# A change to a kernel

A Trainium2 kernel in raw Bass. Each change is traced through the code before it is run; then its result is given, and at the end why.

## The inputs

From the reference program:

~~~python
kernel_name = 'mk_flamingo_gated_d2_seqx_r8_73eee4'
~~~

The reference program's inputs, by name, type and shape:

~~~text
x: float32 [4, 256, 512]
ctx_4096: float32 [4, 64, 512]
mask_1x1xSxS2_ff0: float32 [1, 1, 256, 64]
g_xattn: float32 [2]
g_ffn: float32 [2]
L0_xattn_Wq: float32 [512, 4096]
L0_xattn_Wk: float32 [512, 512]
L0_xattn_Wv: float32 [512, 512]
L0_xattn_Wo: float32 [4096, 512]
L0_ffn_Wg: float32 [1376, 512]
L0_ffn_Wu: float32 [1376, 512]
L0_ffn_Wd: float32 [512, 1376]
L0_ffn_ag: float32 [1376]
L0_ffn_au: float32 [1376]
L0_ffn_ad: float32 [512]
L1_xattn_q_proj_w: float32 [4096, 512]
L1_xattn_k_proj_w: float32 [1024, 512]
L1_xattn_v_proj_w: float32 [1024, 512]
L1_xattn_o_proj_w: float32 [512, 4096]
L1_xattn_q_norm_w: float32 [128]
L1_xattn_k_norm_w: float32 [128]
L1_ffn_W_gate: float16 [1792, 512]
L1_ffn_W_up: float16 [1792, 512]
L1_ffn_W_down: float16 [512, 1792]
~~~

## The kernel

This version passes the check below. Parts that the changes do not touch are left out, as marked.

~~~python
from contextlib import ExitStack
import concourse.bass as bass
from concourse import mybir
F32 = mybir.dt.float32
F32R = mybir.dt.float32r
F16 = mybir.dt.float16
ALU = mybir.AluOpType
ACT = mybir.ActivationFunctionType
AX_X = mybir.AxisListType.X
P = 128
BATCH, SEQ, DM = 4, 256, 512
CTX = 64
HD = 128
HEADS = 32
KV0, KV1 = 4, 8
KC = DM // P
NT = BATCH * SEQ // P
TB = SEQ // P
KVL0 = SEQ + CTX
SCALE = float(HD) ** -0.5
EPS = 1e-5
RING = 4
CHUNK = 1024
PAIRS0 = HEADS // KV0 // 2
UNITS0 = PAIRS0 * BATCH
QLEAD = 3
NCH0 = 3
GH1 = HEADS // KV1
F0, F0_PAD = 1376, 1408
F1 = 1792
NF0, NF1 = F0_PAD // P, F1 // P
def flamingo_two_layers(nc, x, ctxT, mask, g_xattn, g_ffn, wq0, wk0, wv0, wo0, wg0T, wu0T, wd0T,
                        ag, au, ad, wq1T, wk1T, wv1T, wo1T, qnorm, knorm, wg1T, wu1T, wd1T, out):
    ctx = ExitStack()
    def sem(name):
        return ctx.enter_context(nc.semaphore(name))
    def sb(stack, name, shape, dt=F32):
        return stack.enter_context(nc.sbuf_tensor(name, shape, dt))
    def f32(ap):
        return ap.bitcast(F32)
    with ctx:
        x_sb = sb(ctx, "x_sb", [P, NT, DM])
        xT_hi = sb(ctx, "xT_hi", [P, KC, NT * P], F32R)
        xT_lo = sb(ctx, "xT_lo", [P, KC, NT * P], F32R)
        cT_hi = sb(ctx, "cT_hi", [P, KC, BATCH * CTX], F32R)
        cT_lo = sb(ctx, "cT_lo", [P, KC, BATCH * CTX], F32R)
# ... lines 47 to 53 stand in the diff
        ln_rstd = sb(ctx, "ln_rstd", [P, NT])
        neg_half = sb(ctx, "neg_half", [P, NT])
        gates = sb(ctx, "gates", [P, 4])
        tg = sb(ctx, "tg", [P, 4])
        mask_sb = sb(ctx, "mask_sb", [P, TB, CTX])
        qn_w = sb(ctx, "qn_w", [P, 1])
        kn_w = sb(ctx, "kn_w", [P, 1])
# ... lines 61 to 66 stand in the diff
        wo_hi = sb(r0, "wo_hi", [P, 2, 2, DM], F32R)
        wo_lo = sb(r0, "wo_lo", [P, 2, 2, DM], F32R)
        wkv_hi = sb(r0, "wkv_hi", [P, 2, KC, HD], F32R)
        wkv_lo = sb(r0, "wkv_lo", [P, 2, KC, HD], F32R)
# ... lines 71 to 80 left out
        pT_lo = sb(r0, "pT_lo", [P, 2, 2 * SEQ], F32R)
        oT_hi = sb(r0, "oT_hi", [P, 2 * SEQ], F32R)
        oT_lo = sb(r0, "oT_lo", [P, 2 * SEQ], F32R)
        nmax = sb(r0, "nmax", [P, 4])
# ... lines 85 to 108 stand in the diff
        wo1_lo = sb(r1, "wo1_lo", [P, GH1, DM], F32R)
        wkv1_hi = sb(r1, "wkv1_hi", [P, 2, KC, HD], F32R)
        wkv1_lo = sb(r1, "wkv1_lo", [P, 2, KC, HD], F32R)
# ... lines 112 to 127 stand in the diff
        q_var = sb(r1, "q_var", [P, TB * GH1])
        q_rms = sb(r1, "q_rms", [P, TB * GH1])
        k_ss = sb(r1, "k_ss", [P, 2])
        k_var = sb(r1, "k_var", [P, 2])
# ... lines 132 to 136 left out
        def bank(name):
            return ctx.enter_context(nc.psum_tensor(name, [P, 512], F32))
        bank_ss = ctx.enter_context(nc.psum_tensor("bank_s", [P, 2, 512], F32))
        bank_s = [bank_ss[:, 0, :], bank_ss[:, 1, :]]
        bank_t = [bank("bank_t0"), bank("bank_t1"), bank("bank_t2")]
        bank_o = bank("bank_o")
        bank_a, bank_b = bank("bank_a"), bank("bank_b")
        t1_bank, w1_bank, o1_bank, kv1_bank = bank_t[0], bank_t[1], bank_t[2], bank_o
        ffn_g, ffn_u = [bank_s[0], bank_s[1]], [bank_o, bank_a]
        ffn_acc = [bank_t[0], bank_t[1], bank_t[2], bank_b]
        s_stage = [sem(f"stage_loaded{i}") for i in range(RING)]
# ... lines 148 to 154 stand in the diff
        s_half = sem("neg_half_ready")
        s_tg = sem("tg_ready")
        s_ksc = sem("kscale_ready")
        s_chi, s_clo = sem("ctx_hi"), sem("ctx_lo")
        l_stats, l_mv, l_var, l_rstd = sem("ln_stats_done"), sem("ln_mv_done"), sem("ln_var_done"), sem("ln_rstd_done")
        l_xn, l_tr, l_hi, l_lo = sem("ln_out_done"), sem("ln_transposed"), sem("ln_hi_done"), sem("ln_lo_done")
# ... lines 161 to 163 left out
        a_q, a_qhi, a_qlo = sem("a_q"), sem("a_q_hi"), sem("a_q_lo")
        a_s, a_max, a_exp = sem("a_scores"), sem("a_max"), sem("a_exp")
# ... lines 166 to 168 left out
        a_wo, a_acc = sem("a_wo"), sem("a_acc")
# ... lines 170 to 172 left out
        F = [{k: sem(f"f{n}_{k}") for k in ("gu_hi", "gu_lo", "wd_hi", "wd_lo", "gate", "up", "silu", "h",
# ... lines 174 to 184 left out
        b_o, b_acc = sem("b_out"), sem("b_acc")
# ... lines 186 to 221 left out
        NFS = (NF0, NF1)
# ... lines 223 to 227 left out
        ffn_at = [add_ffn(0, wg0T, wu0T, wd0T)]
# ... lines 229 to 241 left out
        for n, (dmas, _, _) in enumerate(stream):
            slot_sum[n % RING] += 16 * len(dmas)
            landed.append(slot_sum[n % RING])
        def chunk_wait(eng, k, per=0, it=0):
            eng.wait_ge(s_stage[k % RING], landed[k] + (it * (landed[k + per] - landed[k]) if per else 0))
        block = ctx.enter_context(nc.Block())
        def load_kv(sp, n, wk, wv, head):
# ... lines 249 to 252 left out
            for w, src in enumerate((wk, wv)):
                sp.dma_start(kv_stage[:, w, :, :], k_rows(src, head * HD, (head + 1) * HD)).then_inc(s_kvst, 16)
        @block.sync
        def _(sp):
            x_rows = x.rearrange("(t p) d -> t p d", p=P)
            for t in range(NT):
                sp.dma_start(x_sb[:, t, :], x_rows[t]).then_inc(s_x[t], 16)
            load_kv(sp, 0, wk0, wv0, 0)
            sp.dma_start(prob[:, :, 0:BATCH * CTX], ctxT.rearrange("(c p) n -> p c n", p=P)).then_inc(s_ctx, 16)
            for n in range(RING):
                for dst, src in stream[n][0]:
                    sp.dma_start(dst, src).then_inc(s_stage[n % RING], 16)
# ... lines 265 to 271 stand in the diff
                if n < l1_base and n % (2 * PAIRS0) == 4 and kv_n < KV0:
                    load_kv(sp, kv_n, wk0, wv0, kv_n)
                    kv_n += 1
                if n in [l1_base - RING] + [l1_base + 4 * j for j in range(1, KV1)]:
                    load_kv(sp, kv_n, wk1T, wv1T, kv_n - KV0)
                    kv_n += 1
# ... lines 278 to 341 stand in the diff
                passes = [(l_h, r_h), (l_h, r_l)] + ([(l_l, r_h)] if l_l else [])
                for n, (a, b) in enumerate(passes):
                    mm = pe.matmul(out_ap, a(c), b(c), start=first and c == chunks[0] and n == 0,
# ... lines 345 to 348 left out
        def pe_q(pe, g, blk, part):
            par, slot_, hh, half = (blk // 4) % 2, blk % 4, blk % 2, blk % 4 // 2
# ... lines 351 to 354 left out
            mm = project(pe, bank_a[:, :],
# ... lines 356 to 360 left out
        def pe_scores(pe, g, i, j):
# ... lines 362 to 369 left out
            for n, (q, kk) in enumerate(((qT_hi, k_hi), (qT_hi, k_lo), (qT_lo, k_hi))):
                mm = pe.matmul(bank_s[j % 2][:, 0:KVL0], q[:, s, q0:q0 + P], kk[:, b, :], start=n == 0, stop=n == 2)
# ... lines 372 to 426 left out
        def pe_v(pe, n):
            for q in range(4):
                mm = pe.transpose(v_bank[n][:, q * P:(q + 1) * P], vT[:, 4 * n + q, :], ident[:, :])
            mm.then_inc(a_v, 1)
        def pe_unit0(pe, g, i, last):
# ... lines 432 to 439 left out
                pe_q(pe, g, i + QLEAD, 0)
# ... lines 441 to 446 stand in the diff
                pe_scores(pe, g, i + 2, 0)
# ... lines 448 to 549 left out
        def ac_unit0(ac, g, i, last):
# ... lines 551 to 553 left out
            for c in range(NCH0):
                ac.wait_ge(a_t, per_g(3 * UNITS0, g) + 3 * i + c + 1)
                ac.activation(pT_hi[:, c, :], bank_t[c][:, :], ACT.Copy).then_inc(a_thi, 1)
# ... lines 557 to 560 left out
                if c == 2 and i == 4 and not last:
                    ac.wait_ge(a_k, per_g(3, g) + 3)
                    ac.wait_ge(a_vT, per_g(3, g) + 3)
# ... lines 564 to 569 stand in the diff
                for j in range(4):
# ... lines 571 to 601 left out
        def ve_norm(ve, g, i, first=False):
# ... lines 603 to 629 left out
        def ve_pT(ve, g, i, c):
            ve.wait_ge(a_thi, per_g(3 * UNITS0, g) + 3 * i + c + 1)
            if c < 2:
                ve.tensor_tensor(pT_lo[:, c, :], bank_t[c][:, :], f32(pT_hi[:, c, :]), ALU.subtract).then_inc(a_tlo, 1)
            else:
                ve.tensor_tensor(pT_hi[CTX:P, c, :], bank_t[c][CTX:P, :], f32(pT_hi[CTX:P, c, :]),
                                 ALU.subtract).then_inc(a_tlo, 1)
        def ve_unit0(ve, g, i, last):
# ... lines 638 to 640 left out
            ve_pT(ve, g, i, 1)
# ... lines 642 to 649 stand in the diff
            if blk:
                ve_q(ve, g, i + QLEAD)
            ve_add0(ve, g, i, 0)
            if ahead:
# ... lines 654 to 659 stand in the diff
                        ve_k(ve, g + 1, step)
# ... lines 661 to 694 left out
        def po_dup(po, g, i):
# ... lines 696 to 698 left out
            r = rinv[:, :].rearrange("p (j r n) -> p j r n", r=1, n=1).broadcast_to([P, 4, 2, CTX])
            po.tensor_tensor(probn[:, :, SEQ:NCH0 * P].rearrange("p j (r n) -> p j r n", r=2), src, r,
                             ALU.mult).then_inc(a_dup, 1)
# ... lines 702 to 707 stand in the diff
            if i % 4 == 2 and not (last and p + 2 >= PAIRS0):
# ... lines 709 to 711 left out
        def po_attn0(po):
# ... lines 713 to 716 left out
            for i in range(UNITS0):
                po_unit0(po, KV0 - 1, i, True)
# ... lines 719 to 731 stand in the diff
            pe.wait_ge(s["gu_lo" if n == 0 else "gu_hi"], m + 1)
            pe.wait_ge(s["h"], m + 1)
            for w, banks, done in ((0, ffn_g, s["gate"]), (1, ffn_u, s["up"])):
                def part(name):
                    return (lambda c: t[name][:, par, w, c, :]) if name in t else None
                project(pe, banks[par][:, :], (part("gu_hi"), part("gu_lo")),
                        (lambda c: xT_hi[:, c, half * 512:(half + 1) * 512],
                         lambda c: xT_lo[:, c, half * 512:(half + 1) * 512])).then_inc(done, 1)
        def pe_down(pe, n, m, ms):
            nf, t, s = NFS[n], ffn_t[n], F[n]
            par, f, half = ms % 2, ms % nf, ms // nf
            pe.wait_ge(s["h_lo"], m + 1)
            pe.wait_ge(s["wd_lo" if n == 0 else "wd_hi"], m + 1)
            passes = [("h_hi", "wd_hi"), ("h_lo", "wd_hi")] + ([("h_hi", "wd_lo")] if n == 0 else [])
            for q in range(4):
                if f == 0 and half == 1:
                    pe.wait_ge(s["x"], q + 1)
                for k, (h, w) in enumerate(passes):
                    mm = pe.matmul(ffn_acc[q][:, :], t[h][:, par, q * P:(q + 1) * P], t[w][:, par, :],
                                   start=f == 0 and k == 0, stop=f == nf - 1 and k == len(passes) - 1)
                if f == nf - 1:
# ... lines 753 to 765 stand in the diff
            t, s = ffn_t[n], F[n]
            k = ffn_at[n]["gu", ms]
            chunk_wait(ac, k, per, it)
            if ms >= 2:
                ac.wait_ge(s["up"], m - 1)
            ac.activation(t["gu_hi"][:, ms % 2], gu_view(slot(k) if n == 0 else slot16(k)),
                          ACT.Copy).then_inc(s["gu_hi"], 1)
        def ac_wd(ac, n, m, ms, it, per):
            nf, t, s = NFS[n], ffn_t[n], F[n]
            k = ffn_at[n]["wd", ms]
            chunk_wait(ac, k, per, it)
            if ms >= 2:
                half, f = divmod(ms - 2, nf)
                if f == nf - 1:
                    ac.wait_ge(s["acc"], 4 * (half + 1))
                else:
                    ac.wait_ge(s["down"], m - 1 - half)
            ac.activation(t["wd_hi"][:, ms % 2, :], (slot(k) if n == 0 else slot16(k))[:, 0:DM],
                          ACT.Copy).then_inc(s["wd_hi"], 1)
        def ac_silu(ac, n, m, ms):
            t, s = ffn_t[n], F[n]
            half = ms // NFS[n]
            ac.wait_ge(s["gate"], m + 1)
            scale = ag_sb[:, bass.ds(m - half * NFS[n], 1)] if n == 0 else 1.0
# ... lines 790 to 807 stand in the diff
                    ac_gu(ac, n, m + 3, ms + 3, it, per)
                if ms + 2 < total:
                    ac_wd(ac, n, m + 2, ms + 2, it, per)
            steps(ac, NFS[n], step)
        def ve_h(ve, n, m, ms):
            t, s = ffn_t[n], F[n]
            half, par = ms // NFS[n], ms % 2
            ve.wait_ge(s["up"], m + 1)
            ve.wait_ge(s["silu"], m + 1)
            if n == 0:
                ve.scalar_tensor_tensor(out=t["h"][:, par, :], in0=ffn_u[par][:, :],
                                        scalar=au_sb[:, bass.ds(m - half * NFS[n], 1)], in1=t["s"][:, par, :],
                                        op0=ALU.mult, op1=ALU.mult).then_inc(s["h"], 1)
            else:
                ve.tensor_tensor(t["h"][:, par, :], ffn_u[par][:, :], t["s"][:, par, :], ALU.mult).then_inc(s["h"], 1)
            ve.wait_ge(s["h_hi"], m + 1)
            ve.tensor_tensor(t["h_lo"][:, par, :], t["h"][:, par, :], f32(t["h_hi"][:, par, :]),
                             ALU.subtract).then_inc(s["h_lo"], 1)
        def ve_ffn_x(ve, n, half):
            t, s = ffn_t[n], F[n]
            for q in range(4):
                tile = 4 * half + q
                ve.wait_ge(s["acc"], tile + 1)
# ... lines 831 to 837 stand in the diff
                                     ALU.add).then_inc(s["x"], 1)
                else:
                    ve.scalar_tensor_tensor(out=x_sb[:, tile, :], in0=ffn_acc[q][:, :], scalar=tg[:, 3:4],
                                            in1=x_sb[:, tile, :], op0=ALU.mult, op1=ALU.add).then_inc(s["x"], 1)
        def ve_ffn(ve, n):
# ... lines 843 to 850 stand in the diff
        def po_gu(po, m, ms):
            t, s = ffn_t[0], F[0]
            po.wait_ge(s["gu_hi"], m + 1)
            split_lo(po, t["gu_lo"][:, ms % 2], gu_view(slot(ffn_at[0]["gu", ms])), t["gu_hi"][:, ms % 2], s["gu_lo"])
        def po_wd(po, m, ms):
            t, s = ffn_t[0], F[0]
# ... lines 857 to 876 stand in the diff
        def pe_q1(pe, j, i, part):
# ... lines 878 to 880 left out
            for hh in range(2):
                mm = project(pe, (bank_a, bank_b)[part][:, hh * SEQ:(hh + 1) * SEQ],
# ... lines 883 to 885 left out
            mm.then_inc(b_q, 1)
        def pe_s1(pe, j, i, part, first=False):
# ... lines 888 to 893 left out
            for h in (2 * part, 2 * part + 1):
                for c in range(TB):
                    at = place1(h, i) * 2 * CTX
                    for n, q in enumerate((q1T_hi, q1T_lo)):
                        mm = pe.matmul(bank_ss[:, c, at:at + 2 * CTX], q[:, h, c * P:(c + 1) * P],
# ... lines 899 to 939 left out
        def pe_krow(pe, g):
# ... lines 941 to 943 left out
            for c in range(2):
                mm = project(pe, kv1_bank[:, c * HD:(c + 1) * HD],
# ... lines 946 to 953 left out
        def pe_kT(pe, g):
            pe.wait_ge(b_kn, g + 1)
            pe.wait_ge(b_vlo, g * 2 + 2)
            for c in range(2):
                mm = pe.transpose(kv1_bank[:, c * P:(c + 1) * P], k_row[:, c, :], ident[:, :])
            mm.then_inc(b_kT, 1)
        def pe_unit1(pe, j, i, last):
# ... lines 961 to 970 left out
                pe_s1(pe, j, i + 1, 1)
# ... lines 972 to 977 stand in the diff
            if next2:
# ... lines 979 to 987 left out
            if not last and i < 2:
# ... lines 989 to 997 stand in the diff
            pe_s1(pe, 0, 0, 0, first=True)
# ... lines 999 to 1009 stand in the diff
                for i in range(UNITS1):
# ... lines 1011 to 1013 left out
        def ac_q1(ac, j, i, part):
            src = (bank_a, bank_b)[part][:, :].rearrange("p (h n) -> p h n", h=2)
            ac.wait_ge(b_q, j * (2 * UNITS1) + 2 * i + part + 1)
            ac.activation(q_sq[:, 2 * part:2 * part + 2, :], src, ACT.Square).then_inc(b_qsq, 1)
            ac.activation(q1T_hi[:, 2 * part:2 * part + 2, :], src, ACT.Copy).then_inc(b_qhi, 1)
# ... lines 1019 to 1069 left out
        def ac_unit1(ac, j, i, last):
            next1, next2 = not (last and i + 1 >= UNITS1), not (last and i + 2 >= UNITS1)
# ... lines 1072 to 1077 stand in the diff
                    ac_wkv(ac, j + (KV0 + 1), wkv1_hi, b_wkv_hi)
                if i == 1:
# ... lines 1080 to 1094 left out
            if next2:
                ac_q1(ac, j, i + 2, 1)
# ... lines 1097 to 1108 stand in the diff
            ac_wo1(ac, 0, 0, 0)
            ac_kv1(ac, 2, 0)
# ... lines 1111 to 1118 stand in the diff
                for i in range(UNITS1):
# ... lines 1120 to 1165 left out
        def ve_vw(ve, j, n, h):
            at = (j + 1) * 16 + (n - 2) * 8 + 2 * h
# ... lines 1168 to 1176 left out
        def ve_kv1(ve, job, g):
# ... lines 1178 to 1182 left out
            elif job == 1:
                ve.wait_ge(b_vhi, g * 2 + 2)
                for (dst, src), (hi, _) in zip(v1_copies(v1_lo, kv1_bank[:, 0:BATCH * CTX]),
                                               v1_copies(v1_hi, kv1_bank[:, 0:BATCH * CTX])):
                    ve.tensor_tensor(dst, src, f32(hi), ALU.subtract).then_inc(b_vlo, 1)
            else:
                ve.wait_ge(b_khi, g + 1)
                ve.scalar_tensor_tensor(out=k1[:, :, 1, :], in0=kv1_bank[:, 0:BATCH * CTX].rearrange("p (b n) -> p b n", b=BATCH),
                                        scalar=kscale[:, 0:1], in1=f32(k1[:, :, 0, :]), op0=ALU.mult,
                                        op1=ALU.subtract).then_inc(b_klo, 1)
        def ve_knorm(ve, g):
            ve.wait_ge(b_krms, g + 1)
            ve.tensor_tensor(k_row[:, :, :], k_row[:, :, :], wide(k_rms[:, :], HD), ALU.mult).then_inc(b_kn, 1)
# ... lines 1196 to 1207 stand in the diff
                ve_log_rms(ve, j, i + 1)
                ve_log_max(ve, j, i + 1)
# ... lines 1210 to 1214 left out
            if next2:
                ve_ss(ve, j, i + 2, 0)
# ... lines 1217 to 1222 stand in the diff
                ve_q1(ve, j, i + 2, 1)
            if not last and i < 2:
# ... lines 1225 to 1245 stand in the diff
                for i in range(UNITS1):
                    ve_unit1(ve, j, i, False)
            for i in range(UNITS1):
                ve_unit1(ve, KV1 - 1, i, True)
        def po_pow(po, out_ap, in_ap, done, wait, value):
            po.wait_ge(wait, value)
            po.tensor_tensor(out_ap, in_ap, neg_half[:, 0:in_ap.shape[1]], ALU.pow).then_inc(done, 1)
# ... lines 1253 to 1257 left out
        def po_norm1(po, j, i, first=False):
# ... lines 1259 to 1261 left out
            po.tensor_tensor(prob1n[:, :, :], prob1[:, :, :], wide(rinv1[:, :], CTX), ALU.mult).then_inc(b_norm, 1)
# ... lines 1263 to 1266 left out
        def po_wo1(po, j, n, part):
            po.wait_ge(b_wo_hi, (j + n) * 2 + part + 1)
            split_lo(po, wo1_lo[:, 2 * part:2 * part + 2, :],
                     slot(l1_chunk(n, "wo", part)).rearrange("p (h n) -> p h n", h=2),
# ... lines 1271 to 1276 stand in the diff
                if i == 0:
                    po_wkv(po, wkv1_hi, wkv1_lo, b_wkv_hi, b_wkv_lo, j + 2)
# ... lines 1279 to 1289 left out
            if i == 1 and not last:
# ... lines 1291 to 1302 stand in the diff
            with po.Fori(0, KV1 - 1) as j:
# ... lines 1304 to 1308 left out
        def _(po):
            po.memset(neg_half[:, :], -0.5).then_inc(s_half, 1)
            po.memset(ident[:, :], 0.0).then_inc(s_ident, 1)
            po.wait_ge(s_ident, 1)
            po.affine_select(out=ident[:, :], in_=ident[:, :], compare_op=ALU.not_equal, fill=1.0, base=0,
# ... lines 1314 to 1378 stand in the diff
           L1_ffn_W_down):
# ... lines 1380 to 1411 left out
~~~

## The check

Each version is built for the chip and then run in the instruction-level simulator with its race detector on. The run must end, and the outputs must be finite and agree with the reference within bounds. A version can fail by a data race, a semaphore race, a deadlock, NaN or inf, wrong values, a read of memory that it has not written, or a refusal by the build. The simulator fills memory that was never written with NaN and refuses most reads of bytes that still belong to an earlier tile.

## Change 1, to the kernel above

~~~diff
--- before.py
+++ after.py
@@ -47,7 +47,7 @@
         ident = sb(ctx, "ident", [P, P])
         stage = sb(ctx, "stage", [P, RING, CHUNK])
         kv_stage = sb(ctx, "kv_stage", [P, 2, KC, HD])
-        ln_out = sb(ctx, "ln_out", [P, 2, DM])
+        ln_out = sb(ctx, "ln_out", [P, 4, DM])
         ln_stats = sb(ctx, "ln_stats", [P, NT, 6])
         ln_mv = sb(ctx, "ln_mv", [P, NT, 2])
         ln_var = sb(ctx, "ln_var", [P, NT])
@@ -61,6 +61,8 @@
         kscale = sb(ctx, "kscale", [P, 1])
         ag_sb = sb(ctx, "ag_sb", [P, NF0])
         au_sb = sb(ctx, "au_sb", [P, NF0])
+        ad_row = sb(ctx, "ad_row", [P, DM])
+        tgad = sb(ctx, "tgad", [P, DM])
         r0 = ExitStack()
         wq_hi = sb(r0, "wq_hi", [P, 2, KC, 2 * HD], F32R)
         wq_lo = sb(r0, "wq_lo", [P, 2, KC, 2 * HD], F32R)
@@ -85,24 +87,34 @@
         rsum = sb(r0, "rsum", [P, 4])
         rinv = sb(r0, "rinv", [P, 4])
         r0.close()
-        def ffn_buffers(n, parts):
+        def ffn_buffers(n, parts, behind=0):
             r = ExitStack()
+            if behind:
+                sb(r, f"ffn{n}_behind", [P, behind])
             t = {}
             for part in parts:
                 t["gu_" + part] = sb(r, f"gu{n}_{part}", [P, 2, 2, KC, P], F32R)
+            for part in parts:
                 t["wd_" + part] = sb(r, f"wd{n}_{part}", [P, 2, DM], F32R)
             t["s"] = sb(r, f"silu{n}", [P, 2, 2 * SEQ])
             t["h"] = sb(r, f"h{n}", [P, 2, 2 * SEQ])
             t["h_hi"] = sb(r, f"h{n}_hi", [P, 2, 2 * SEQ], F32R)
             t["h_lo"] = sb(r, f"h{n}_lo", [P, 2, 2 * SEQ], F32R)
             if n == 0:
-                t["ad"] = sb(r, "ad_row", [P, DM])
-                t["tgad"] = sb(r, "tgad", [P, DM])
                 t["scaled"] = sb(r, "scaled", [P, 2, DM])
             r.close()
             return t
-        ffn_t = [ffn_buffers(0, ("hi", "lo")), ffn_buffers(1, ("hi",))]
+        VW, Q1, L1 = 8 * DM, GH1 * SEQ, TB * GH1 * CTX
+        ffn_t = [ffn_buffers(0, ("hi", "lo")), ffn_buffers(1, ("hi",), behind=2 * VW + 3 * Q1 + 3 * L1)]
         r1 = ExitStack()
+        vw_hi = sb(r1, "vw_hi", [P, 2, 2, 2, DM], F32R)
+        vw_lo = sb(r1, "vw_lo", [P, 2, 2, 2, DM], F32R)
+        q1T_hi = sb(r1, "q1T_hi", [P, GH1, SEQ], F32R)
+        q1T_lo = sb(r1, "q1T_lo", [P, GH1, SEQ], F32R)
+        q_sq = sb(r1, "q_sq", [P, GH1, SEQ])
+        logit = sb(r1, "logit", [P, TB * GH1, CTX])
+        prob1 = sb(r1, "prob1", [P, TB * GH1, CTX])
+        prob1n = sb(r1, "prob1n", [P, TB * GH1, CTX])
         wq1_hi = sb(r1, "wq1_hi", [P, 2, KC, 2 * HD], F32R)
         wq1_lo = sb(r1, "wq1_lo", [P, 2, KC, 2 * HD], F32R)
         wo1_hi = sb(r1, "wo1_hi", [P, GH1, DM], F32R)
@@ -112,16 +124,8 @@
         k1 = sb(r1, "k1", [P, BATCH, 2, CTX], F32R)
         v1_hi = sb(r1, "v1_hi", [P, 2, 3, CTX], F32R)
         v1_lo = sb(r1, "v1_lo", [P, 2, 3, CTX], F32R)
-        vw_hi = sb(r1, "vw_hi", [P, 2, 2, 2, DM], F32R)
-        vw_lo = sb(r1, "vw_lo", [P, 2, 2, 2, DM], F32R)
         k_row = sb(r1, "k_row", [P, 2, HD])
         k_sq = sb(r1, "k_sq", [P, 2, HD])
-        q1T_hi = sb(r1, "q1T_hi", [P, GH1, SEQ], F32R)
-        q1T_lo = sb(r1, "q1T_lo", [P, GH1, SEQ], F32R)
-        q_sq = sb(r1, "q_sq", [P, GH1, SEQ])
-        logit = sb(r1, "logit", [P, TB * GH1, CTX])
-        prob1 = sb(r1, "prob1", [P, TB * GH1, CTX])
-        prob1n = sb(r1, "prob1n", [P, TB * GH1, CTX])
         p1T_hi = sb(r1, "p1T_hi", [P, 2, SEQ], F32R)
         p1T_lo = sb(r1, "p1T_lo", [P, 2, SEQ], F32R)
         q_ss = sb(r1, "q_ss", [P, TB, GH1])
@@ -148,7 +152,6 @@
         s_x = [sem(f"x_loaded{i}") for i in range(NT)]
         s_ctx = sem("ctx_loaded")
         s_small = sem("small_loaded")
-        s_ad = sem("ad_loaded")
         s_kvst = sem("kv_stage_loaded")
         s_out = sem("out_stored")
         s_ident = sem("ident_ready")
@@ -265,7 +268,8 @@
             for dst, src in ((gates[:, 0:2], g_xattn.rearrange("(a n) -> a n", a=1).broadcast_to([P, 2])),
                              (gates[:, 2:4], g_ffn.rearrange("(a n) -> a n", a=1).broadcast_to([P, 2])),
                              (mask_sb[:, :, :], mask.rearrange("(c p) n -> p c n", p=P)),
-                             (qn_w[:, :], qnorm), (kn_w[:, :], knorm), (ag_sb[:, :], ag), (au_sb[:, :], au)):
+                             (qn_w[:, :], qnorm), (kn_w[:, :], knorm), (ag_sb[:, :], ag), (au_sb[:, :], au),
+                             (ad_row[:, :], ad.rearrange("(a n) -> a n", a=1).broadcast_to([P, DM]))):
                 sp.dma_start(dst, src).then_inc(s_small, 16)
             kv_n = 1
             for n in range(RING, len(stream)):
@@ -278,64 +282,56 @@
                 sp.wait_ge(stream[n - RING][1], stream[n - RING][2])
                 for dst, src in stream[n][0]:
                     sp.dma_start(dst, src).then_inc(s_stage[n % RING], 16)
-                if n == ffn_at[0]["gu", 2]:
-                    sp.wait_ge(a_acc, 2 * KV0 * UNITS0 + 2)
-                    sp.dma_start(ffn_t[0]["ad"][:, :],
-                                 ad.rearrange("(a n) -> a n", a=1).broadcast_to([P, DM])).then_inc(s_ad, 16)
             o_rows = out.rearrange("(t p) d -> t p d", p=P)
             for t in range(NT):
                 sp.wait_ge(F[1]["x"], t + 1)
                 sp.dma_start(o_rows[t], x_sb[:, t, :]).then_inc(s_out, 16)
             sp.wait_ge(s_out, 16 * NT)
-        def ln_vector(ve, k, x_ready):
-            n0 = NT * k
-            for t in range(NT):
+        def ve_ln_stats(ve, k, b, x_ready):
+            for t in (2 * b, 2 * b + 1):
                 x_ready(t)
                 ve.bn_stats(ln_stats[:, t, :], x_sb[:, t, :]).then_inc(l_stats, 1)
-                if t >= 1:
-                    ve.wait_ge(l_stats, n0 + t)
-                    ve.bn_aggr(ln_mv[:, t - 1, :], ln_stats[:, t - 1, :]).then_inc(l_mv, 1)
-                if t == NT // 2 + 1:
-                    ln_eps(ve, k, 0)
-            ve.wait_ge(l_stats, n0 + NT)
-            ve.bn_aggr(ln_mv[:, NT - 1, :], ln_stats[:, NT - 1, :]).then_inc(l_mv, 1)
-            ln_eps(ve, k, 1)
-            for t in range(NT + 1):
-                if t < NT:
-                    if t % (NT // 2) == 0:
-                        ve.wait_ge(l_rstd, 2 * k + t // (NT // 2) + 1)
-                    if t >= 2:
-                        ve.wait_ge(l_tr, n0 + t - 1)
-                    ve.tensor_scalar(ln_out[:, t % 2, :], x_sb[:, t, :], ln_mv[:, t, 0:1], ln_rstd[:, t:t + 1],
-                                     ALU.subtract, ALU.mult).then_inc(l_xn, 1)
-                if t >= 1:
-                    ve.wait_ge(l_hi, n0 + t)
-                    ve.tensor_tensor(xT_lo[:, :, (t - 1) * P:t * P],
-                                     bank_t[(t - 1) % 2][:, :].rearrange("p (c n) -> p c n", c=KC),
-                                     f32(xT_hi[:, :, (t - 1) * P:t * P]), ALU.subtract).then_inc(l_lo, 1)
-        def ln_eps(ve, k, half):
-            a, b = half * NT // 2, (half + 1) * NT // 2
-            ve.wait_ge(l_mv, NT * k + b)
-            ve.tensor_scalar(ln_var[:, a:b], ln_mv[:, a:b, 1], EPS, None, ALU.add).then_inc(l_var, 1)
-        def ln_gpsimd(po, k):
-            for half in range(2):
-                a, b = half * NT // 2, (half + 1) * NT // 2
-                po.wait_ge(l_var, 2 * k + half + 1)
-                po.tensor_tensor(ln_rstd[:, a:b], ln_var[:, a:b], neg_half[:, a:b], ALU.pow).then_inc(l_rstd, 1)
-        def ln_tensor(pe, k):
-            for t in range(NT):
+            for t in (2 * b, 2 * b + 1):
+                ve.wait_ge(l_stats, NT * k + t + 1)
+                ve.bn_aggr(ln_mv[:, t, :], ln_stats[:, t, :]).then_inc(l_mv, 1)
+            ve.wait_ge(l_mv, NT * k + 2 * b + 2)
+            ve.tensor_scalar(ln_var[:, 2 * b:2 * b + 2], ln_mv[:, 2 * b:2 * b + 2, 1], EPS, None,
+                             ALU.add).then_inc(l_var, 1)
+        def po_ln(po, k, b):
+            po.wait_ge(l_var, BATCH * k + b + 1)
+            po.tensor_tensor(ln_rstd[:, 2 * b:2 * b + 2], ln_var[:, 2 * b:2 * b + 2], neg_half[:, 0:2],
+                             ALU.pow).then_inc(l_rstd, 1)
+        def ve_ln_norm(ve, k, b):
+            ve.wait_ge(l_rstd, BATCH * k + b + 1)
+            if BATCH * k + b >= 2:
+                ve.wait_ge(l_tr, NT * k + 2 * b - 2)
+            for t in (2 * b, 2 * b + 1):
+                ve.tensor_scalar(ln_out[:, t % 4, :], x_sb[:, t, :], ln_mv[:, t, 0:1], ln_rstd[:, t:t + 1],
+                                 ALU.subtract, ALU.mult).then_inc(l_xn, 1)
+        def pe_ln(pe, k, b, banks):
+            for t in (2 * b, 2 * b + 1):
                 pe.wait_ge(l_xn, NT * k + t + 1)
-                if t >= 2:
-                    pe.wait_ge(l_lo, NT * k + t - 1)
                 for c in range(KC):
-                    mm = pe.transpose(bank_t[t % 2][:, c * P:(c + 1) * P], ln_out[:, t % 2, c * P:(c + 1) * P],
-                                      ident[:, :])
+                    mm = pe.transpose(banks[t % 2][:, c * P:(c + 1) * P], ln_out[:, t % 4, c * P:(c + 1) * P], ident[:, :])
                 mm.then_inc(l_tr, 1)
-        def ln_scalar(ac, k):
-            for t in range(NT):
+        def ac_ln(ac, k, b, banks):
+            for t in (2 * b, 2 * b + 1):
                 ac.wait_ge(l_tr, NT * k + t + 1)
-                ac.activation(xT_hi[:, :, t * P:(t + 1) * P],
-                              bank_t[t % 2][:, :].rearrange("p (c n) -> p c n", c=KC), ACT.Copy).then_inc(l_hi, 1)
+                ac.activation(xT_hi[:, :, t * P:(t + 1) * P], banks[t % 2][:, :].rearrange("p (c n) -> p c n", c=KC),
+                              ACT.Copy).then_inc(l_hi, 1)
+        def ve_ln_lo(ve, k, b, banks):
+            for t in (2 * b, 2 * b + 1):
+                ve.wait_ge(l_hi, NT * k + t + 1)
+                ve.tensor_tensor(xT_lo[:, :, t * P:(t + 1) * P], banks[t % 2][:, :].rearrange("p (c n) -> p c n", c=KC),
+                                 f32(xT_hi[:, :, t * P:(t + 1) * P]), ALU.subtract).then_inc(l_lo, 1)
+        ln0_banks = ((bank_t[0], bank_t[1]), (bank_s[0], bank_s[1]))
+        ln1_banks = (bank_s[0], bank_s[1])
+        ln2_banks = (bank_t[1], bank_t[2])
+        ln3_banks = (bank_a, bank_b)
+        x_after = (lambda eng, t: eng.wait_ge(s_x[t], 16),
+                   lambda eng, t: eng.wait_ge(a_acc, 2 * KV0 * BATCH * PAIRS0 + 2 - NT + t + 1),
+                   lambda eng, t: eng.wait_ge(F[0]["x"], t + 1),
+                   lambda eng, t: eng.wait_ge(b_acc, 1 + 2 * BATCH * KV1 - NT + t + 1))
         def project(pe, out_ap, lhs, rhs, chunks=range(KC), first=True, last=True):
             (l_h, l_l), (r_h, r_l) = lhs, rhs
             for c in chunks:
@@ -441,6 +437,12 @@
             if i == 14 and not last:
                 pe.wait_ge(a_klo, per_g(3, g) + 6)
             pe_pv(pe, g, i)
+            if last and i >= 14:
+                if i == 14:
+                    pe.wait_ge(a_exp, 4 * KV0 * UNITS0 + 2)
+                else:
+                    pe.wait_ge(l_lo, NT + 2)
+                pe_ln(pe, 1, i - 14, ln1_banks)
             if blk:
                 pe_q(pe, g, i + QLEAD, 1)
             if ahead:
@@ -564,6 +566,13 @@
                     ac_wkv(ac, g + 1, wkv_hi, a_wkv_hi)
             ac.wait_ge(a_pv, per_g(UNITS0, g) + i + 1)
             ac.activation(oT_hi[:, :], bank_o[:, :], ACT.Copy).then_inc(a_ohi, 1)
+            if last and i == 13:
+                ac.wait_ge(a_q, KV0 * UNITS0)
+                ac_gu(ac, 0, 0, 0, 0, 0)
+            if last and i >= 14:
+                ac_ln(ac, 1, i - 14, ln1_banks)
+                if i == 14:
+                    ac_gu(ac, 0, 1, 1, 0, 0)
             if blk:
                 ac_q(ac, g, i + QLEAD)
             if ahead:
@@ -642,8 +651,12 @@
             ve_pT(ve, g, i, 2)
             if not (last and i == UNITS0 - 1):
                 ve_norm(ve, g, i + 1)
+            if last and i >= 14:
+                ve_ln_norm(ve, 1, i - 14)
             ve.wait_ge(a_ohi, per_g(UNITS0, g) + i + 1)
             ve.tensor_tensor(oT_lo[:, :], bank_o[:, :], f32(oT_hi[:, :]), ALU.subtract).then_inc(a_olo, 1)
+            if last and i >= 14:
+                ve_ln_lo(ve, 1, i - 14, ln1_banks)
             if ahead:
                 ve_max(ve, g, i + 2, 0)
                 ve_max(ve, g, i + 2, 1)
@@ -654,6 +667,8 @@
                 ve_max(ve, g, i + 2, 2)
                 ve_max(ve, g, i + 2, 3)
             ve_add0(ve, g, i, 1)
+            if last and i in (13, 14):
+                ve_ln_stats(ve, 1, i - 13, lambda t: x_after[1](ve, t))
             if not last:
                 if i == 13:
                     for step in range(3):
@@ -702,6 +717,9 @@
         def po_unit0(po, g, i, last):
             if not (last and i == UNITS0 - 1):
                 po_dup(po, g, i + 1)
+            if last and i >= 14:
+                po_ln(po, 1, i - 14)
+                po_gu(po, i - 14, i - 14)
             p = i // 4
             if i % 4 == 1 and not (last and p + 1 >= PAIRS0):
                 po_wo(po, g, p + 1)
@@ -719,13 +737,21 @@
         def steps(eng, nf, step):
             for half in range(2):
                 first, end = half * nf, (half + 1) * nf
-                step(first, first, 0, 0)
-                rounds = (min(end - 2, 2 * nf - 4) - first) // 2
+                for m in range(first, first + 3):
+                    step(m, m, 0, 0)
+                rounds = (min(end - 2, 2 * nf - 4) - first - 2) // 2
                 with eng.Fori(0, rounds) as it:
-                    for s in range(1, 3):
+                    for s in range(3, 5):
                         step(it * 2 + (first + s), first + s, it, RING)
-                for m in range(first + 2 * rounds + 1, end):
+                for m in range(first + 2 * rounds + 3, end):
                     step(m, m, 0, 0)
+        def ffn_ln(n, m):
+            plan = [(2 * n + 1, 2), (2 * n + 1, 3), None] + ([(2, 0), (2, 1), None] if n == 0 else [])
+            at = [0, 1, 2] + [NFS[n], NFS[n] + 1, NFS[n] + 2] * (n == 0)
+            if not isinstance(m, int) or m not in at:
+                return None, None
+            p = at.index(m)
+            return plan[p], plan[p - 1] if p else None
         def pe_gu(pe, n, m, ms):
             t, s = ffn_t[n], F[n]
             par, half = ms % 2, ms // NFS[n]
@@ -753,13 +779,22 @@
                     mm.then_inc(s["acc"], 1)
             if f != nf - 1:
                 mm.then_inc(s["down"], 1)
-        def pe_ffn(pe, n, k):
+        def pe_ffn(pe, n, x_done):
+            k = 2 * n + 1
             pe.wait_ge(l_lo, NT * k + NT // 2)
             pe_gu(pe, n, 0, 0)
-            pe.wait_ge(l_lo, NT * k + NT)
             def step(m, ms, it, per):
+                _, finish = ffn_ln(n, m)
+                _, before = ffn_ln(n, m - 1)
+                if before:
+                    pe.wait_ge(l_lo, NT * before[0] + 2 * before[1] + 2)
                 if ms + 1 < 2 * NFS[n]:
                     pe_gu(pe, n, m + 1, ms + 1)
+                if finish:
+                    pe.wait_ge(F[n]["h_lo"], m + 1)
+                    pe_ln(pe, *finish, (ffn_g[m % 2], ffn_u[m % 2]))
+                if isinstance(m, int) and m == 0:
+                    x_done(pe)
                 pe_down(pe, n, m, ms)
             steps(pe, NFS[n], step)
         def ac_gu(ac, n, m, ms, it, per):
@@ -790,18 +825,17 @@
             ac.activation(t["s"][:, ms % 2, :], ffn_g[ms % 2][:, :], ACT.Silu, scale=scale).then_inc(s["silu"], 1)
             ac.wait_ge(s["h"], m + 3)
             ac.activation(t["h_hi"][:, ms % 2, :], t["h"][:, ms % 2, :], ACT.Copy).then_inc(s["h_hi"], 1)
-        def ac_ffn(ac, n, k, before):
+        def ac_ffn(ac, n, x_done):
             total = 2 * NFS[n]
-            ac.sem_inc(F[n]["h"], 2)
-            before()
-            ac_gu(ac, n, 0, 0, 0, 0)
-            ln_scalar(ac, k)
-            ac_gu(ac, n, 1, 1, 0, 0)
+            x_done(ac)
             ac_wd(ac, n, 0, 0, 0, 0)
             ac_silu(ac, n, 0, 0)
             ac_gu(ac, n, 2, 2, 0, 0)
             ac_wd(ac, n, 1, 1, 0, 0)
             def step(m, ms, it, per):
+                _, finish = ffn_ln(n, m)
+                if finish:
+                    ac_ln(ac, *finish, (ffn_g[m % 2], ffn_u[m % 2]))
                 if ms + 1 < total:
                     ac_silu(ac, n, m + 1, ms + 1)
                 if ms + 3 < total:
@@ -831,7 +865,7 @@
                 if n == 0:
                     if tile >= 2:
                         ve.wait_ge(s["x"], tile - 1)
-                    ve.tensor_tensor(t["scaled"][:, q % 2, :], ffn_acc[q][:, :], t["tgad"][:, :],
+                    ve.tensor_tensor(t["scaled"][:, q % 2, :], ffn_acc[q][:, :], tgad[:, :],
                                      ALU.mult).then_inc(s["scaled"], 1)
                     ve.wait_ge(s["scaled"], tile + 1)
                     ve.tensor_tensor(x_sb[:, tile, :], x_sb[:, tile, :], t["scaled"][:, q % 2, :],
@@ -843,8 +877,14 @@
             nf = NFS[n]
             ve_h(ve, n, 0, 0)
             def step(m, ms, it, per):
+                begin, finish = ffn_ln(n, m)
+                if finish:
+                    ve_ln_lo(ve, *finish, (ffn_g[m % 2], ffn_u[m % 2]))
                 if ms + 1 < 2 * nf:
                     ve_h(ve, n, m + 1, ms + 1)
+                if begin:
+                    ve_ln_stats(ve, *begin, lambda t: x_after[begin[0]](ve, t))
+                    ve_ln_norm(ve, *begin)
                 if ms % nf == nf - 1:
                     ve_ffn_x(ve, n, ms // nf)
             steps(ve, nf, step)
@@ -857,20 +897,25 @@
             po.wait_ge(s["wd_hi"], m + 1)
             split_lo(po, t["wd_lo"][:, ms % 2, :], slot(ffn_at[0]["wd", ms])[:, 0:DM], t["wd_hi"][:, ms % 2, :],
                      s["wd_lo"])
-        def po_ffn0(po):
-            total = 2 * NF0
-            po_gu(po, 0, 0)
-            ln_gpsimd(po, 1)
-            po_gu(po, 1, 1)
-            po_wd(po, 0, 0)
-            po_gu(po, 2, 2)
-            po_wd(po, 1, 1)
+        def po_ffn(po, n):
+            total = 2 * NFS[n]
+            if n == 0:
+                po_wd(po, 0, 0)
+                po_gu(po, 2, 2)
+                po_wd(po, 1, 1)
             def step(m, ms, it, per):
-                if ms + 3 < total:
+                if n == 0 and ms + 3 < total:
                     po_gu(po, m + 3, ms + 3)
-                if ms + 2 < total:
+                if n == 0 and ms + 2 < total:
                     po_wd(po, m + 2, ms + 2)
-            steps(po, NF0, step)
+                begin, _ = ffn_ln(n, m)
+                if begin:
+                    po_ln(po, *begin)
+            if n == 0:
+                steps(po, NFS[n], step)
+            else:
+                for m in range(2):
+                    step(m, m, 0, 0)
         UNITS1 = BATCH
         def place1(h, i):
             return h ^ (i % 2)
@@ -972,6 +1017,10 @@
             if next2:
                 pe_vw(pe, j, i // 2 + 1, i % 2 * 2)
             pe_o1(pe, j, i, 0)
+            if last and i >= 2:
+                if i == 3:
+                    pe.wait_ge(l_lo, 3 * NT + 2)
+                pe_ln(pe, 3, i - 2, ln3_banks)
             if i == 2 and not last:
                 pe.wait_ge(b_ss, j * (2 * UNITS1) + 2 * i + 4)
                 pe_kT(pe, j + 1)
@@ -989,9 +1038,10 @@
                 pe.wait_ge(b_ss, j * (2 * UNITS1) + 2 * i + 5)
                 (pe_krow, pe_v1)[i](pe, j + 1)
         def pe_attn1(pe):
-            pe.wait_ge(l_lo, 2 * NT + NT)
+            pe.wait_ge(F[0]["h"], 2 * NF0 + 2)
             pe_krow(pe, 0)
             pe_q1(pe, 0, 0, 0)
+            pe.wait_ge(F[0]["x"], NT)
             pe_q1(pe, 0, 0, 1)
             pe_v1(pe, 0)
             pe_kT(pe, 0)
@@ -999,11 +1049,15 @@
             pe_s1(pe, 0, 0, 1)
             pe_sqT(pe, 0, 0, 0)
             pe_q1(pe, 0, 1, 0)
+            pe_ln(pe, 2, 2, ln2_banks)
             pe.wait_ge(b_ss, 1)
             pe_sqT(pe, 0, 0, 1)
             pe_q1(pe, 0, 1, 1)
             pe.wait_ge(b_ss, 2)
             pe_sqT(pe, 0, 1, 0)
+            pe.wait_ge(l_lo, 2 * NT + 6)
+            pe_ln(pe, 2, 3, ln2_banks)
+            pe.wait_ge(l_lo, 3 * NT)
             for h in range(GH1):
                 pe_vw(pe, -1, 2, h)
             with pe.Fori(0, KV1 - 1) as j:
@@ -1072,6 +1126,9 @@
             ac_p1T(ac, j, i)
             if next1:
                 ac_cross(ac, j, i + 1)
+            if last and i >= 2:
+                ac_gu(ac, 1, i - 2, i - 2, 0, 0)
+                ac_ln(ac, 3, i - 2, ln3_banks)
             if not last:
                 if i == 0:
                     ac.wait_ge(b_v, j + 1)
@@ -1097,12 +1154,11 @@
             if not last and i < 2:
                 ac_kv1(ac, i, j + 1)
         def ac_attn1(ac):
-            ac.wait_ge(F[0]["x"], NT)
             ac_wkv(ac, KV0, wkv1_hi, b_wkv_hi)
             ac_wq1(ac, 0, 0, 0)
             ac_wq1(ac, 0, 0, 1)
-            ln_scalar(ac, 2)
             ac_kv1(ac, 0, 0)
+            ac.wait_ge(F[0]["x"], NT)
             ac_q1(ac, 0, 0, 0)
             ac_q1(ac, 0, 0, 1)
             ac_kv1(ac, 1, 0)
@@ -1111,8 +1167,10 @@
             ac_wo1(ac, 0, 0, 1)
             ac_cross(ac, 0, 0)
             ac_q1(ac, 0, 1, 0)
+            ac_ln(ac, 2, 2, ln2_banks)
             ac_q1(ac, 0, 1, 1)
             ac_exp1(ac, 0, 0)
+            ac_ln(ac, 2, 3, ln2_banks)
             for h in range(GH1):
                 ac_vw(ac, -1, 2, h)
             with ac.Fori(0, KV1 - 1) as j:
@@ -1196,12 +1254,16 @@
         def ve_unit1(ve, j, i, last):
             next1, next2 = not (last and i + 1 >= UNITS1), not (last and i + 2 >= UNITS1)
             ve_p1T(ve, j, i)
+            if last and i >= 2:
+                ve_ln_norm(ve, 3, i - 2)
             if next1:
                 ve_ss(ve, j, i + 1, 1)
                 ve_log_add(ve, j, i + 1)
             if next2:
                 ve_vw(ve, j, i // 2 + 1, i % 2 * 2)
             ve_add1(ve, j, i, 0)
+            if last and i >= 2:
+                ve_ln_lo(ve, 3, i - 2, ln3_banks)
             if i == 2 and not last:
                 ve_kv1(ve, 2, j + 1)
             if next1:
@@ -1217,6 +1279,8 @@
             ve_add1(ve, j, i, 1)
             if next2:
                 ve_vw(ve, j, i // 2 + 1, i % 2 * 2 + 1)
+            if last and i in (1, 2):
+                ve_ln_stats(ve, 3, i - 1, lambda t: x_after[3](ve, t))
             if i == 1 and not last:
                 ve_knorm(ve, j + 1)
             if next2:
@@ -1225,21 +1289,27 @@
                 ve_kv1(ve, i, j + 1)
         def ve_attn1(ve):
             ve_kv1(ve, 0, 0)
+            ve_ln_stats(ve, 2, 2, lambda t: x_after[2](ve, t))
             ve_q1(ve, 0, 0, 0)
             ve_knorm(ve, 0)
             ve_q1(ve, 0, 0, 1)
             ve_kv1(ve, 1, 0)
             ve_kv1(ve, 2, 0)
+            ve_ln_norm(ve, 2, 2)
             ve_log_add(ve, 0, 0)
             ve_ss(ve, 0, 0, 0)
             ve_q1(ve, 0, 1, 0)
+            ve_ln_lo(ve, 2, 2, ln2_banks)
             ve_ss(ve, 0, 0, 1)
+            ve_ln_stats(ve, 2, 3, lambda t: x_after[2](ve, t))
             ve_log_rms(ve, 0, 0)
             ve_log_max(ve, 0, 0)
             ve_log_sub(ve, 0, 0)
             ve_q1(ve, 0, 1, 1)
             ve_ss(ve, 0, 1, 0)
+            ve_ln_norm(ve, 2, 3)
             ve_rec1(ve, 0, 0)
+            ve_ln_lo(ve, 2, 3, ln2_banks)
             for h in range(GH1):
                 ve_vw(ve, -1, 2, h)
             with ve.Fori(0, KV1 - 1) as j:
@@ -1271,6 +1341,8 @@
                      wo1_hi[:, 2 * part:2 * part + 2, :], b_wo_lo)
         def po_unit1(po, j, i, last):
             next1 = not (last and i + 1 >= UNITS1)
+            if last and i >= 2:
+                po_ln(po, 3, i - 2)
             if next1:
                 po_pow(po, q_rms[:, :], q_var[:, :], b_rms, b_var, j * UNITS1 + i + 2)
             if not last:
@@ -1291,12 +1363,13 @@
                 po_wq1(po, j, 1, 0)
         def po_attn1(po):
             po_wkv(po, wkv1_hi, wkv1_lo, b_wkv_hi, b_wkv_lo, 1)
-            ln_gpsimd(po, 2)
             po_wq1(po, 0, 0, 0)
             po_wq1(po, 0, 0, 1)
             po_pow(po, k_rms[:, :], k_var[:, :], b_krms, b_kvar, 1)
+            po_ln(po, 2, 2)
             po_wo1(po, 0, 0, 0)
             po_pow(po, q_rms[:, :], q_var[:, :], b_rms, b_var, 1)
+            po_ln(po, 2, 3)
             po_log_mask(po, 0, 0)
             po_wo1(po, 0, 0, 1)
             po_norm1(po, 0, 0, first=True)
@@ -1314,65 +1387,73 @@
                              pattern=[[-1, P]], channel_multiplier=1).then_inc(s_ident, 1)
             po.wait_ge(s_half, 1)
             po_wkv(po, wkv_hi, wkv_lo, a_wkv_hi, a_wkv_lo, 1)
-            ln_gpsimd(po, 0)
+            for b in range(BATCH):
+                po_ln(po, 0, b)
             po.wait_ge(s_chi, 1)
             split_lo(po, cT_lo[:, :, :], prob[:, :, 0:BATCH * CTX], cT_hi[:, :, :], s_clo)
             po_wq(po, 0, 0)
             po_wo(po, 0, 0)
             po_wq(po, 0, 1)
             po_attn0(po)
-            po_ffn0(po)
+            po_ffn(po, 0)
             po_attn1(po)
-            ln_gpsimd(po, 3)
+            po_ffn(po, 1)
         @block.scalar
         def _(ac):
             ac.sem_inc(a_exp, 2)
+            for f in F:
+                ac.sem_inc(f["h"], 2)
             ac_wkv(ac, 0, wkv_hi, a_wkv_hi)
             ac.wait_ge(s_ctx, 16)
             split_hi(ac, cT_hi[:, :, :], prob[:, :, 0:BATCH * CTX], s_chi)
-            ln_scalar(ac, 0)
+            for b in range(BATCH):
+                ac_ln(ac, 0, b, ln0_banks[b % 2])
             ac_wq(ac, 0, 0)
             ac_wo(ac, 0, 0)
             ac_wq(ac, 0, 1)
-            ac.wait_ge(s_small, 16 * 7)
+            ac.wait_ge(s_small, 16 * 8)
             ac.activation(tg[:, :], gates[:, :], ACT.Tanh).then_inc(s_tg, 1)
             ac_attn0(ac)
-            ac_ffn(ac, 0, 1, lambda: ac.wait_ge(a_acc, 2 * KV0 * UNITS0 + 2))
+            ac_ffn(ac, 0, lambda eng: eng.wait_ge(a_acc, 2 * KV0 * UNITS0 + 2))
             ac_attn1(ac)
-            ac_ffn(ac, 1, 3, lambda: ac.wait_ge(b_acc, 1 + 2 * UNITS1 * KV1))
+            ac_ffn(ac, 1, lambda eng: eng.wait_ge(b_acc, 1 + 2 * UNITS1 * KV1))
         @block.vector
         def _(ve):
             ve.sem_inc(b_acc, 1)
             ve.sem_inc(a_acc, 2)
             ve.sem_inc(a_olo, 1)
-            ln_vector(ve, 0, lambda t: ve.wait_ge(s_x[t], 16))
-            ve.wait_ge(s_small, 16 * 7)
+            ln0 = ((0, 0, ve_ln_stats), (0, 1, ve_ln_stats), (0, 0, ve_ln_norm), (0, 2, ve_ln_stats), (0, 1, ve_ln_norm),
+                   (0, 0, ve_ln_lo), (0, 3, ve_ln_stats), (0, 2, ve_ln_norm), (0, 1, ve_ln_lo), (0, 3, ve_ln_norm),
+                   (0, 2, ve_ln_lo), (0, 3, ve_ln_lo))
+            for k, b, what in ln0:
+                if what is ve_ln_stats:
+                    what(ve, k, b, lambda t: x_after[0](ve, t))
+                elif what is ve_ln_norm:
+                    what(ve, k, b)
+                else:
+                    what(ve, k, b, ln0_banks[b % 2])
+            ve.wait_ge(s_small, 16 * 8)
             ve.scalar_tensor_tensor(out=kscale[:, :], in0=qn_w[:, :], scalar=SCALE, in1=kn_w[:, :], op0=ALU.mult,
                                     op1=ALU.mult).then_inc(s_ksc, 1)
             ve.wait_ge(s_tg, 1)
+            ve.tensor_scalar(tgad[:, :], ad_row[:, :], tg[:, 2:3], None, ALU.mult).then_inc(F[0]["tgad"], 1)
             ve.wait_ge(s_ksc, 1)
+            ve.wait_ge(F[0]["tgad"], 1)
             ve_attn0(ve)
-            ln_vector(ve, 1, lambda t: ve.wait_ge(a_acc, 2 * KV0 * UNITS0 + 2 - NT + t + 1))
-            ve.wait_ge(s_ad, 16)
-            ve.tensor_scalar(ffn_t[0]["tgad"][:, :], ffn_t[0]["ad"][:, :], tg[:, 2:3], None,
-                             ALU.mult).then_inc(F[0]["tgad"], 1)
-            ve.wait_ge(F[0]["tgad"], 1)
             ve_ffn(ve, 0)
-            ln_vector(ve, 2, lambda t: ve.wait_ge(F[0]["x"], t + 1))
             ve_attn1(ve)
-            ln_vector(ve, 3, lambda t: ve.wait_ge(b_acc, 1 + 2 * UNITS1 * KV1 - NT + t + 1))
             ve_ffn(ve, 1)
         @block.tensor
         def _(pe):
             pe.wait_ge(s_ident, 2)
-            ln_tensor(pe, 0)
+            for b in range(BATCH):
+                if b >= 2:
+                    pe.wait_ge(l_lo, 2 * b - 2)
+                pe_ln(pe, 0, b, ln0_banks[b % 2])
             pe_attn0(pe)
-            ln_tensor(pe, 1)
-            pe_ffn(pe, 0, 1)
-            ln_tensor(pe, 2)
+            pe_ffn(pe, 0, lambda eng: eng.wait_ge(a_acc, 2 * KV0 * UNITS0 + 2))
             pe_attn1(pe)
-            ln_tensor(pe, 3)
-            pe_ffn(pe, 1, 3)
+            pe_ffn(pe, 1, lambda eng: eng.wait_ge(b_acc, 1 + 2 * UNITS1 * KV1))
 def kernel(x, ctx_4096, mask_1x1xSxS2_ff0, g_xattn, g_ffn, L0_xattn_Wq, L0_xattn_Wk, L0_xattn_Wv, L0_xattn_Wo,
            L0_ffn_Wg, L0_ffn_Wu, L0_ffn_Wd, L0_ffn_ag, L0_ffn_au, L0_ffn_ad, L1_xattn_q_proj_w, L1_xattn_k_proj_w,
            L1_xattn_v_proj_w, L1_xattn_o_proj_w, L1_xattn_q_norm_w, L1_xattn_k_norm_w, L1_ffn_W_gate, L1_ffn_W_up,
~~~

### Trace

1. Hunks in diff order.
- `ln_out` grows from 2 to 4 slots. `ad_row` and `tgad` move to permanent space.
- `ffn_buffers` gains `behind` and groups the `gu` parts first. The `r1` order changes, with `vw`, `q1T`, `q_sq`, `logit` and `prob1` first.
- `s_ad` and its late DMA go, and `s_small` now reaches 128.
- LayerNorm is split per batch: `ve_ln_stats`, `po_ln`, `ve_ln_norm`, `pe_ln`, `ac_ln`, `ve_ln_lo`, with a bank pair per use.
- `*_unit0` at i>=13 starts LN 1 and the first two FFN-0 `gu` chunks.
- `steps` peels three trips per half, then enters `Fori`. `ffn_ln` places LN batches inside the FFN steps, in banks `ffn_g`/`ffn_u`.
- `pe_ffn`, `ac_ffn`, `ve_ffn`, `po_ffn` call these. `*_attn1` and `*_unit1` take the LN 2 remainder and LN 3.
- The engine bodies are rewired.

2. Does early `gu` data land on live weights? `gu0_hi` holds 2·2·4·128 = 2048 floats, 8192 bytes, which equals `wq_hi` ([2, KC, 2*HD] = 2048). `gu0_lo` likewise covers `wq_lo`. The write follows `ac.wait_ge(a_q, KV0 * UNITS0)`, a count of 64, the total of 4 groups of 16 blocks; the left-out lines hold the increment. `po_gu` waits on `gu_hi`, which follows that. Closed on the printed lines.

3. Does layer 1 write over live FFN-0 buffers? FFN 0 takes 8+8+4+4+4+4+4+4+4 = 44 KiB. In `r1`, `vw` takes 0-32 KiB, `q1T_hi` 32-36, `q1T_lo` 36-40, `q_sq` 40-44, `logit` from 44, and `wq1_hi` begins at 12800 floats = 50 KiB. The early `ac_wkv` and `ac_wq1` therefore miss FFN 0. `ac_q1` writes `q_sq` and `q1T_hi` only after `ac.wait_ge(F[0]["x"], NT)`. Closed.

4. `behind` is 2·4096 + 3·1024 + 3·512 = 12800 floats, so `gu1_hi` sits exactly on `wq1_hi`. `ac_gu(ac, 1, 0, ...)` runs at i=2 of the last group; ACT already ran `ac_q1(ac, j, i + 2, 1)` at i=1, whose `b_q` wait covers the last query projection. Closed.

5. LN 1 in attention 0. Stats of batch 0 at i=13 wait for `a_acc` 123 and 124; after unit 12 the count is 2·61+2 = 124, and the unit order gives batch 0 there. PE at i=14 waits for `a_exp` 4·64+2 before writing `bank_s`. At i=15 PE waits `l_lo` NT+2 before reusing it. `pe_ffn` waits `l_lo` NT+4 before `pe_gu(0)`, and VectorE's read of `bank_o` for `oT_lo` precedes that `ve_ln_lo`. Closed.

6. `steps` for n=0, half 0: first=0, end=11, rounds = (min(9,18) − 0 − 2)//2 = 3. Trips m=0,1,2 are Python ints. m=3..8 come from `step(it * 2 + (first + s), first + s, it, RING)`, so `m` is a loop expression there. m=9,10 are ints again.

7. `ffn_ln(0, m)`: at m=0 begin (1,2); at m=1 begin (1,3), finish (1,2); at m=2 finish (1,3). For a non-int, `if not isinstance(m, int) or m not in at: return None, None`.

8. Could the first trips deadlock? VectorE step 0 starts (1,2) and needs `l_rstd` from Pool, which runs `po_gu(3)` and `po_wd(2)` first. Those need `ac_gu(3)` (`up` >= 2, from `pe_gu(1)`) and `ac_wd(2)` (`down` >= 1, from `pe_down(0)`). PE step 0 does both before any LN work. ACT needs h(1), already issued by VectorE before its stats. No cycle.

9. Bank reuse on PE at m=1. `pe_ln(1, 2)` writes `ffn_g[1]`, `ffn_u[1]` after `pe.wait_ge(F[n]["h_lo"], m + 1)`. At m=2, `before` is (1,2), so PE waits `l_lo` >= NT + 6 and then issues `pe_gu(3)` into parity 1. That reuse is ordered.

10. Bank reuse at m=2. `pe_ln(1, 3)` writes `ffn_g[0]` = `bank_s[0]` and `ffn_u[0]` = `bank_o`, with readers `ac_ln` and `ve_ln_lo`. The next step is m=3, the first `Fori` trip. There `ffn_ln(n, m - 1)` gets an expression and returns None, so `if before:` emits no wait. `pe_gu(4)` then writes `banks[par]` with par = 4 % 2 = 0: the same two banks. Does some other wait cover the readers?

11. `pe_gu(4)` waits `gu_lo` >= 5 and `h` >= 5.
- `h` starts at 2 by `ac.sem_inc(f["h"], 2)`, so 5 means h(0), h(1), h(2). VectorE issues h(2) in its step 1 as `ve_h(ve, n, m + 1, ...)`. `ve_ln_lo(1, 3)` comes in its step 2, ahead of h(3), the sixth count. Value 5 precedes the read.
- `gu_lo` 5 follows `gu_hi` 5, from `ac_gu(4)` as `m + 3` in ACT step 1. `ac_ln(1, 3)` is in ACT step 2, later on that queue. Not covered.
- `pe_down(2)` between them waits `h_lo` 3 (VectorE step 1) and `wd_lo` 3 (`ac_wd(2)`, ACT step 0). Not covered.
So nothing orders ACT's and VectorE's reads of `bank_s[0]` and `bank_o` before the matmuls of `pe_gu(4)`.

12. Could it be harmless because different bytes are touched? `pe_ln` fills four 128-column blocks, the full 512-column bank on 128 partitions, and `pe_gu` writes `banks[par][:, :]`. The same bytes are both overwritten and read. The Trainium skill's PSUM page also makes TensorE writes colliding with ScalarE or VectorE accesses of one bank and quadrant a hardware error, not an arbitrated stall.

13. The second half repeats it. first=11, m=11..13 are ints, rounds = (min(20,18) − 11 − 2)//2 = 2, so m=14 is in `Fori`. `pe_ln(2, 1)` at m=13 uses parity 1, and `pe_gu(15)` at m=14 writes parity 1 with no `l_lo` wait. FFN 1 has the m=2 to m=3 case as well.

14. Remaining places, briefly. `pe_attn1` waits `F[0]["h"]` 24, so VectorE is finished with `bank_o` and `bank_a`; `bank_b` waits on `x`. `tgad` is written after `s_small` 128 and `s_tg`, and is waited for once. LN 2 batches 0 and 1 rewrite tiles 0-3 only, while half 1 reads tiles 4-7.

15. Weighing: allocation, LN 1 in attention and the first FFN trips hold up. The first fault met is in FFN 0 at m=3, where `pe_gu(4)` overwrites the banks of LN (1,3) with no ordering against their readers. The missing wait is structural, whatever the timing. The forecast is a data race in PSUM; wrong values would only be a later sign of it.

Verdict before the run: it fails with a data race (chance of passing: 7 in 100).

### Result

The version failed with a data race.

~~~text
PsumBankConflict: PSUM bank conflict (core 0): PE WRITE(bank_s) and the earlier Activation READ(bank_s) both use PSUM bank 0, partitions 0-31, and nothing orders them: the earlier instruction is Activation instruction #680 and engine PE is only synchronized with Activation instructions through #679.
Prior Instruction I-2266 : ACT Activation wait:S[ln_transposed]>=15 out=[dt.float32r@xT_hi_set+768:[[4096, 128], [1024, 4], [1, 128]]] in=[dt.float32@bank_s_set:[[1024, 128], [1, 512]], 0, 1, 0] func=ActivationFunctionType.Copy  update:S[ln_hi_done]++1
Current Instruction I-8421 :  PE Matmult wait:S[f0_h]>=R[PE_tmp_8417] out=[dt.float32@bank_s_set:[[1024, 128], [1, 512]]] in=[dt.float32r@xT_hi_set:[[4096, 128], [1, 512]], dt.float32r@gu0_hi_set:[[2048, 128], [1, 128]]] start_tensor_calc=True stop_tensor_calc=False tile_size=(128, 128) tile_position=(0, 0) 
~~~

## Trying a fix

Steps 10 and 11 found this fault: Activation #680, waiting `ln_transposed`>=15, is the tile 6 read in `ac_ln(1, 3)`, and I-8421 is the loop's first `pe_gu` into `bank_s`. The `l_lo` wait must follow each `finish` step itself, which also mends step 13's cases.

~~~diff
--- before.py
+++ after.py
@@ -786,7 +786,4 @@
             def step(m, ms, it, per):
                 _, finish = ffn_ln(n, m)
-                _, before = ffn_ln(n, m - 1)
-                if before:
-                    pe.wait_ge(l_lo, NT * before[0] + 2 * before[1] + 2)
                 if ms + 1 < 2 * NFS[n]:
                     pe_gu(pe, n, m + 1, ms + 1)
@@ -797,4 +794,6 @@
                     x_done(pe)
                 pe_down(pe, n, m, ms)
+                if finish:
+                    pe.wait_ge(l_lo, NT * finish[0] + 2 * finish[1] + 2)
             steps(pe, NFS[n], step)
         def ac_gu(ac, n, m, ms, it, per):
~~~

The wait now stands in the peeled step, so `l_lo` 16 precedes the loop's `pe_gu(4)`, and `l_lo` 20 precedes `pe_gu(15)`. VectorE waits on `l_hi` before each `l_lo`, so both readers are covered. PE issues `pe_ln` and `pe_down` before waiting, and ACT and VectorE need no later PE work there, so no cycle appears. Left-out lines in the second attention could still hide a fault behind the first. Chance of passing: 84 in 100.

The patched version passed the check.

The run confirms that the conflict is gone in the simulator, and no later fault shows; the patched version was not run on a chip. The patch cures the fault and keeps every LayerNorm batch where the change put it. For batches that already had a wait, the order on PE is unchanged. FFN 0's second half and FFN 1 take the same lines, but no run tested them alone.

## Why change 1 failed

Two engines' accesses to one PSUM bank in the same 32-partition quadrant need an order between them. That rule comes from the message; the missing wait comes from the code. Before the change, LayerNorm used `bank_t` in a phase of its own, and `pe_ffn` waited for `l_lo` at `NT * k + NT` before `steps`.

That phase wait also protected `xT`. In the failing version the last `l_lo` wait on PE in half 0 is 14, and `pe_gu(11)` reads tiles 4 to 7. That read is ordered all the same: `pe_gu(11)` waits for `h` >= 12, that is h(9), which VectorE issues after `ve_ln_lo(1, 3)`, and that call waits for `l_hi`. Only the banks, written again already by `pe_gu(4)`, were left without an order.

A chip would be exposed too: the bank's bytes can be overwritten before they are read, and the Trainium skill's PSUM page says overlapping access by two engines raises `PSUM_COLLISION`.

The trace in hindsight. The forecast was right, and steps 10 and 11 decided it. The recount agrees: 3 rounds then 2, trips m=3..8, `h` 5 = 2 + 3, and `l_lo` 14 guarding m=2. Step 2 rested on left-out `a_q` increments, as it said; step 5 took the unit order from partly printed code. The failing run settles the ACT read in `bank_s`. VectorE's read in step 11 and the repeats in step 13 (m=13 to m=14, and FFN 1) are not in the message; the patched version guards all of them by the moved wait.

To carry over. When a wait is emitted by a build-time test on the loop index, check the first trip of the runtime loop after the peeled ones: a guard that looks back with `m - 1` vanishes there, so trace who last read the bank that trip overwrites.
